# A change to a kernel

A Trainium2 kernel in Tile for eight cores. Each change is traced through the code before it is run; then its result is given, and at the end why.

## The inputs

From the reference program:

~~~python
kernel_name = 'mk_adj_resnorm_d2_adj_r2_43287d'
~~~

The reference program's inputs, by name, type and shape, before any split over the cores:

~~~text
x: bfloat16 [64, 128, 256]
adj: bfloat16 [128, 128]
L0_gnn_Wq: bfloat16 [256, 256]
L0_gnn_Wk: bfloat16 [256, 256]
L0_gnn_Wv: bfloat16 [256, 256]
L1_gnn_w_qkv: bfloat16 [256, 768]
L1_gnn_w_proj: bfloat16 [256, 256]
L1_gnn_b_proj: bfloat16 [256]
L1_gnn_ln_gamma: bfloat16 [256]
L1_gnn_ln_beta: bfloat16 [256]
~~~

## The kernel

This version passes the check below.

~~~python
import numpy as np
import ml_dtypes
from concourse import bass, libnrt, mybir
F32 = mybir.dt.float32
BF = mybir.dt.bfloat16
ALU = mybir.AluOpType
ACTF = mybir.ActivationFunctionType
NB = 8
NP = 4
D = 256
H = 8
HD = 32
EPS = 1e-5
NEG = -1e30
PE, ACT, DVE, POOL = "PE", "ACT", "DVE", "POOL"
LETTER = {"P": PE, "A": ACT, "D": DVE, "O": POOL}
COL = 0.5
SLACK = 0.15
OFFS = (0.0,3.0,6.0,9.0)
SHOW = True
POOLB = (2, 2, 2, 0)
SAFE = 3600.0 * HD / (D * D)
GOFF = 8.0
BETAP = (False, False, False, False)
LNA = (False, False, False, False)
LNB = (True, True, True, True)
ROOT = (False, False, False, True)
PLAN = """
z3 tm2:D x11_0 e3_0 bbr:O r0 rn3 x11_3:O gat0 xt1c2 tt1_0 kc1:A pa1_3 f0_3 nm2 xt1 rm0 fsq0_2 adjc tm0_3:O gat4 o0 e0_0 y1_0 ve3 x10_3:O vc0 r3 nc0
fsq1_2 f1_1:D v1c2 rm2 e1_1 tt0_1 k2 tt0_0 otc1_3 n1 z2 pa0_0 vc1 on1_3 y0_0 sq0_1 sc2 grt e0_1 gat1 ot0 z1 xt12 v1c3:D e3_2 f0_0 e2_2 gabs sq0_0 warm
q2 ot0_3 zc1:A ve10_3 otc1 pj0 tt0_3 tt1_2 xt10 sq0_2 rn2 e01_3 v0 on0 ve21 nc3 sc1 av0_0 e3_1 pj0_3 em2_2:O av1_0 ve20 f1_3 r1 pa1_2 av0_2 tt1_3
pa0_2 fsq0_1 tm1 on1 sq1_3 ve11_3 tbl zc3:A rsq0 pa0_1 n3 q1 e1_0 pj1_3 qc3:A vc2:A xt2 btc y1_3 xt11 x10_2 ve11 rm3 on0_3 qc2:D n0 safe pa0_3 o3 v1
pa1_0 fsq0_3 k1 sq0_3 z0 pa1_1 f1_0:D ot1_3 xt3 sq1_0 qc1:D tm1_3:D x10_1 em2_1:D nc1 pq0_3 xt1c0:A ve21_3 f0_2:A pj1 ve1 v12 tt1_1 av0_1 mb k3 adjt
av1_3 ve0 rm1 wvt gat2 y1_1 xtc2 k0 rs2 gat3 vc3 wcc0:O on2 bt y0_3 fsq1_1 ot1 f1_2:D o1 xt1c3 av1_2 q3 e10_3 zc0:D x10_0:O wvtc y0_1 y0_2 gram nm0
e1_2 nc2 gat7 y1_2 b2 rsq2:A e11_3 xt0 r2 zc2 gmax pj2 sc3 rs av1_1 xtc0 e2_0 v11 ve10 v3 fsq1_0 ve20_3 ve12 v1c1 sq1_2 em2_0 e31_3 v2 b0 grm xt13
e0_2 ot2 xtc1:A gat5 e21_3 e30_3 em3_2:D b3 v1c0:A tt0_2 e00_3 otc0_3 em3_0 fsq1_3 av0_3 x11_1 otc0 f0_1:D rn0 qc0 xt1c1:A kc0:A x11_2 pq1_3 b1 rsq3
q0 v10 xtc3:A grow kc2 fsq0_0 nm1 wcc2:D e2_1 ve2 sq1_1 em3_1 v13 ve22 e20_3 rsq1:A n2 sc0 pr0_3 wcc1 pr1_3 o2 bsum tm0:O otc2:D rn1 gat6 kc3:D
"""
SPLIT = (False, False, False, True)
def input_shard_spec():
    return {"x": (("core_a", "core_b", "hbm"), None, None)}
class Op:
    __slots__ = ("name", "engs", "fn", "deps", "alloc", "uses", "off", "idx", "tail", "prio")
class Sched:
    def __init__(self, latency, slack):
        self.ops, self.by, self.avail = [], {}, {}
        self.latency, self.slack = latency, slack
    def ready_at(self, name, t):
        self.avail[name] = t
    def op(self, name, engs, fn, deps=(), alloc=(), uses=(), off=0.0):
        o = Op()
        o.name, o.fn, o.deps, o.alloc, o.uses, o.off = name, fn, list(deps), list(alloc), list(uses), off
        o.engs = engs if isinstance(engs, list) else [engs]
        o.idx = len(self.ops)
        self.ops.append(o)
        assert name not in self.by, name
        self.by[name] = o
    def run(self):
        readers, after = {}, {}
        for o in self.ops:
            for b in o.alloc + o.uses:
                readers[b] = readers.get(b, 0) + 1
            for d in o.deps:
                after.setdefault(d, []).append(o)
        def tail(o):
            if getattr(o, "tail", None) is None:
                o.tail = max([tail(a) for a in after.get(o.name, [])], default=0.0) + o.engs[0][1] + self.latency[o.engs[0][0]]
            return o.tail
        for o in self.ops:
            o.tail = None
        for o in self.ops:
            o.prio = o.off - tail(o)
        for at, w in enumerate(PLAN.split()):
            name, _, eng = w.partition(":")
            o = self.by[name]
            o.prio = at
            if eng:
                o.engs = [g for g in o.engs if g[0] == LETTER[eng]]
        fin, fin_eng = dict(self.avail), {}
        eng_t = {PE: 0.0, ACT: 0.0, DVE: 0.0, POOL: 0.0}
        banks = [(0.0, k) for k in range(8)]
        held, last = {}, {}
        pending = list(self.ops)
        order = []
        while pending:
            cands = []
            for o in pending:
                if any(d not in fin for d in o.deps) or len(banks) < len(o.alloc):
                    continue
                tb = max([b[0] for b in sorted(banks)[: len(o.alloc)]], default=0.0)
                best = None
                for eng, cost in o.engs:
                    t = max(eng_t[eng], tb)
                    for d in o.deps:
                        fe = fin_eng.get(d)
                        t = max(t, fin[d] + (0.06 if fe == eng else self.latency[fe]))
                    if best is None or t + cost < best[2]:
                        best = (eng, t, t + cost)
                cands.append((o, *best))
            assert cands, "no op can start: " + ", ".join(o.name for o in pending[:8])
            first = min(c[2] for c in cands) + self.slack
            o, eng, t, end = min((c for c in cands if c[2] <= first), key=lambda c: (c[0].prio, c[0].idx))
            pending.remove(o)
            eng_t[eng] = end
            fin[o.name], fin_eng[o.name] = end, eng
            banks.sort()
            for b in o.alloc:
                held[b] = banks.pop(0)[1]
            got = {b: held[b] for b in o.alloc + o.uses}
            for b in o.alloc + o.uses:
                last[b] = max(last.get(b, 0.0), end + self.latency[eng])
                readers[b] -= 1
                if readers[b] == 0:
                    banks.append((last[b], held[b]))
            order.append((t, end, eng, o, got))
        order.sort(key=lambda r: (r[0], r[3].idx))
        self.spans = {}
        for t, end, eng, o, got in order:
            for b in got:
                lo, hi, k = self.spans.get(b, (t, end, got[b]))
                self.spans[b] = (min(lo, t), max(hi, last[b]), k)
        return order
    def fill(self, order, make, cost):
        pe = [r for r in order if r[2] == PE]
        extra = []
        for a, b in zip(pe, pe[1:]):
            n = int((b[0] - a[1] - 0.25) * 0.75 / cost)
            lo, hi = a[1], b[0]
            if n < 1:
                continue
            busy = {k for l, h, k in self.spans.values() if l - 0.3 < hi and h + 0.3 > lo}
            free = [k for k in range(8) if k not in busy]
            if not free:
                continue
            o = Op()
            o.name, o.alloc, o.idx, o.fn = f"fill{len(extra)}", [f"fill{len(extra)}"], -1, None
            o.fn = make(o.name, n)
            extra.append((a[1] + 0.01, a[1] + n * cost, PE, o, {o.name: free[0]}))
        order += extra
        order.sort(key=lambda r: (r[0], r[3].idx))
def kernel(tc, ins, outs):
    nc = tc.nc
    out = outs[0]
    consts = np.concatenate([np.eye(128), np.kron(np.eye(4), np.ones((HD, 1)))], axis=1)
    const_d = nc.inline_tensor(consts.astype(np.float32).astype(ml_dtypes.bfloat16), name="consts")
    with (
        tc.sbuf_pool(name="cst", bufs=1) as cst,
        tc.psum_pool(name="ps", bufs=1) as pp,
    ):
        x_sb = [cst.tile([128, 2, D], BF, name=f"x_sb{p}") for p in range(NP)]
        xv = ins["x"].rearrange("b n d -> n b d")
        cst_sb = cst.tile([128, 132], BF, name="cst_sb")
        ident, hind = cst_sb[:, 0:128], cst_sb[:, 128:132]
        wq = cst.tile([128, 2, D], BF, name="wq")
        wk_ = cst.tile([128, 2, D], BF, name="wk_")
        wv = cst.tile([128, 2, D], BF, name="wv")
        wqkv = cst.tile([128, 2, 3 * D], BF, name="wqkv")
        wpr = cst.tile([128, 2, D], BF, name="wpr")
        adj = cst.tile([128, 128], BF, name="adj_sb")
        gam = cst.tile([128, D], BF, name="gam")
        betar = cst.tile([128, D], BF, name="betar")
        brow = cst.tile([128, D], BF, name="brow")
        nc.sync.dma_start(out=wq[:], in_=ins["L0_gnn_Wq"].rearrange("(t p) d -> p t d", p=128))
        nc.scalar.dma_start(out=wk_[:], in_=ins["L0_gnn_Wk"].rearrange("(t p) d -> p t d", p=128))
        nc.sync.dma_start(out=x_sb[0][:], in_=xv[:, 0:2, :])
        nc.scalar.dma_start(out=cst_sb[:], in_=const_d[:, :])
        nc.sync.dma_start(out=x_sb[1][:], in_=xv[:, 2:4, :])
        nc.scalar.dma_start(out=wv[:], in_=ins["L0_gnn_Wv"].rearrange("(t p) d -> p t d", p=128))
        nc.sync.dma_start(out=adj[:], in_=ins["adj"][:, :])
        nc.scalar.dma_start(out=wqkv[:], in_=ins["L1_gnn_w_qkv"].rearrange("(t p) d -> p t d", p=128))
        nc.sync.dma_start(out=x_sb[2][:], in_=xv[:, 4:6, :])
        nc.sync.dma_start(out=wpr[:], in_=ins["L1_gnn_w_proj"].rearrange("(t p) d -> p t d", p=128))
        nc.sync.dma_start(out=brow[:], in_=ins["L1_gnn_b_proj"][:].unsqueeze(0).broadcast_to([128, D]))
        nc.sync.dma_start(out=gam[:], in_=ins["L1_gnn_ln_gamma"][:].unsqueeze(0).broadcast_to([128, D]))
        nc.sync.dma_start(out=betar[:], in_=ins["L1_gnn_ln_beta"][:].unsqueeze(0).broadcast_to([128, D]))
        nc.sync.dma_start(out=x_sb[3][:], in_=xv[:, 6:8, :])
        epsc = cst.tile([128, 1], F32, name="epsc")
        dumm = cst.tile([1, 1], F32, name="dumm")
        nc.vector.memset(epsc[:], EPS)
        neghalf = cst.tile([128, 2], F32, name="neghalf")
        avg = cst.tile([128, 128], BF, name="avg")
        ones_col = cst.tile([128, 1], BF, name="ones_col")
        warm = cst.tile([128, 512], BF, name="warm")
        nc.vector.memset(warm[:], 0.0)
        nc.vector.memset(neghalf[:], -0.5)
        nc.vector.memset(avg[:], 1.0 / 128)
        nc.vector.memset(ones_col[:], 1.0)
        v1 = [cst.tile([128, 2, H, 33], BF, name=f"v1_{p}") for p in range(NP)]
        for p in range(NP):
            nc.gpsimd.memset(v1[p][:, :, :, 32:33], 1.0)
        bt = cst.tile([128, 2, D], BF, name="bt")
        wvt = cst.tile([128, 2, D], BF, name="wvt")
        mb = cst.tile([128, 128], BF, name="mb")
        wcc = cst.tile([128, 2, D], BF, name="wcc")
        bcc = cst.tile([128, D], BF, name="bcc")
        rs = cst.tile([128, 2], F32, name="rs")
        rb = cst.tile([128, 1], F32, name="rb")
        jw = cst.tile([128, D], BF, name="jw")
        outc = [cst.tile([128, 2, D], BF, name=f"outc{p}") for p in range(NP)]
        lat = {PE: 0.2, ACT: 0.2, DVE: 0.15, POOL: 0.1, None: 0.0}
        S = Sched(lat, SLACK)
        for name, t in dict(wq=3.6, wk=4.0, x0=4.2, ident=4.4, x1=4.8, wv=5.1, adj=5.4, wqkv=6.9, x2=7.2, wpr=7.6, brow=7.8, gam=8.0, beta=8.2, x3=8.6).items():
            S.ready_at(name, t)
        P = {}
        tiles = {}
        def sb(name, shape, dt=BF):
            if name not in tiles:
                tiles[name] = cst.tile(shape, dt, name=name)
            return tiles[name]
        def f32b(b):
            return P[b]
        def copy(eng, o, i):
            if eng == ACT:
                nc.scalar.copy(o, i)
            else:
                nc.vector.tensor_copy(o, i)
        def cols(n, k=1):
            return n * COL / 1000 + 0.02 * k
        CP32 = [(ACT, 0.478), (DVE, 0.598)]
        CP16 = [(DVE, 0.331), (ACT, 0.478)]
        def f_warm(e):
            for _ in range(8):
                nc.tensor.matmul(P["w"][:], lhsT=warm[:, 0:128], rhs=warm[:], start=True, stop=True)
        S.op("warm", (PE, 4.0), f_warm, alloc=["w"])
        def f_bt(e):
            for dt_ in range(2):
                for t in range(2):
                    nc.tensor.matmul(P["bt"][:, dt_ * 256:(dt_ + 1) * 256], lhsT=wq[:, t, dt_ * 128:(dt_ + 1) * 128], rhs=wk_[:, t, :], start=(t == 0), stop=(t == 1))
        S.op("bt", (PE, cols(1024)), f_bt, deps=["wq", "wk"], alloc=["bt"])
        S.op("btc", (ACT, 0.478), lambda e: copy(e, bt[:].rearrange("p t d -> p (t d)"), P["bt"][:]), deps=["bt"], uses=["bt"])
        def f_wvt(e):
            pst = P["wvt"].bitcast16()
            for t in range(2):
                for dt_ in range(2):
                    nc.tensor.transpose(pst[:, dt_ * 256 + t * 128: dt_ * 256 + (t + 1) * 128], wv[:, t, dt_ * 128:(dt_ + 1) * 128], ident)
        S.op("wvt", (PE, cols(512)), f_wvt, deps=["wv", "ident"], alloc=["wvt"])
        S.op("wvtc", CP16, lambda e: copy(e, wvt[:].rearrange("p t d -> p (t d)"), P["wvt"].bitcast16()[:]), deps=["wvt"], uses=["wvt"])
        adjt = cst.tile([128, 128], BF, name="adjt")
        def f_adj(e):
            nc.tensor.transpose(P["adj"].bitcast16()[:, 0:128], adj[:], ident)
        S.op("adjt", (PE, cols(128)), f_adj, deps=["adj", "ident"], alloc=["adj"])
        S.op("mb", (DVE, 0.131), lambda e: nc.vector.tensor_scalar(mb[:], P["adj"].bitcast16()[:, 0:128], 0.0, NEG, op0=ALU.is_equal, op1=ALU.mult), deps=["adjt"], uses=["adj"])
        gabs = cst.tile([128, 4, 128], BF, name="gabs")
        growb = cst.tile([128, 2], BF, name="growb")
        gmax = cst.tile([1, 2], F32, name="gmax")
        gprod = cst.tile([1, 1], F32, name="gprod")
        safe = cst.tile([1, 1], mybir.dt.int32, name="safe")
        def f_gram(e):
            for w in range(2):
                for et in range(2):
                    for t in range(2):
                        blk = wqkv[:, t, w * D + et * 128: w * D + (et + 1) * 128]
                        nc.tensor.matmul(P["gram"][:, (w * 2 + et) * 128:(w * 2 + et + 1) * 128], lhsT=blk, rhs=blk, start=(t == 0), stop=(t == 1))
        def f_gabs(e):
            nc.scalar.activation(gabs[:].rearrange("p k c -> p (k c)"), P["gram"][:], ACTF.Abs)
        def f_grow(e):
            for k in range(4):
                nc.tensor.matmul(P["grow"][:, k * 4:(k + 1) * 4], lhsT=gabs[:, k, :], rhs=hind, start=True, stop=True)
        def f_grm(e):
            nc.vector.tensor_reduce(growb[:], P["grow"][:, 0:16].rearrange("p (w c) -> p w c", w=2), axis=mybir.AxisListType.X, op=ALU.max)
        def f_grt(e):
            for w in range(2):
                nc.tensor.matmul(P["grow"][0:1, 128 + w * 128:256 + w * 128], lhsT=growb[:, w:w + 1], rhs=ident, start=True, stop=True)
        def f_gmax(e):
            nc.vector.tensor_reduce(gmax[:], P["grow"][0:1, 128:384].rearrange("p (w c) -> p w c", w=2), axis=mybir.AxisListType.X, op=ALU.max)
        def f_safe(e):
            nc.gpsimd.tensor_tensor(gprod[:], gmax[:, 0:1], gmax[:, 1:2], op=ALU.mult)
            nc.gpsimd.tensor_scalar(safe[:], gprod[:], SAFE, None, op0=ALU.is_le)
        S.op("gram", (PE, cols(1024)), f_gram, deps=["wqkv"], alloc=["gram"], off=GOFF)
        S.op("gabs", (ACT, 0.478), f_gabs, deps=["gram"], uses=["gram"], off=GOFF)
        S.op("grow", (PE, 0.16), f_grow, deps=["gabs"], alloc=["grow"], off=GOFF)
        S.op("grm", (DVE, 0.09), f_grm, deps=["grow"], uses=["grow"], off=GOFF)
        S.op("grt", (PE, 0.22), f_grt, deps=["grm"], uses=["grow"], off=GOFF)
        S.op("gmax", (DVE, 0.33), f_gmax, deps=["grt"], uses=["grow"], off=GOFF)
        S.op("safe", (POOL, 0.4), f_safe, deps=["gmax"], off=GOFF)
        S.op("adjc", (DVE, 0.131), lambda e: nc.vector.tensor_copy(adjt[:], P["adj"].bitcast16()[:, 0:128]), deps=["adjt"], uses=["adj"])
        def f_rs(e):
            g = nc.vector
            g.tensor_reduce(rs[:], wpr[:], axis=mybir.AxisListType.X, op=ALU.add)
            g.tensor_reduce(rb[:], brow[:], axis=mybir.AxisListType.X, op=ALU.add)
        def f_wcc(i):
            def f(e):
                g = nc.vector if e == DVE else nc.gpsimd
                if i < 2:
                    g.tensor_scalar(wcc[:, i, :], wpr[:, i, :], rs[:, i:i + 1], None, op0=ALU.add)
                else:
                    g.tensor_scalar(bcc[:], brow[:], rb[:], None, op0=ALU.add)
            return f
        def f_rs2(e):
            nc.gpsimd.tensor_scalar(rs[:], rs[:], -1.0 / D, None, op0=ALU.mult)
            nc.gpsimd.tensor_scalar(rb[:], rb[:], -1.0 / D, None, op0=ALU.mult)
        if any(LNB):
            bsum = cst.tile([128, 1], F32, name="bsum")
            S.op("bsum", (DVE, 0.34), lambda e: nc.vector.tensor_reduce(bsum[:], betar[:], axis=mybir.AxisListType.X, op=ALU.add), deps=["beta"])
        S.op("rs", (DVE, 0.95), f_rs, deps=["wpr", "brow"])
        S.op("rs2", (POOL, 0.3), f_rs2, deps=["rs"])
        for i in range(3):
            S.op(f"wcc{i}", [(POOL, 0.92), (DVE, 0.26)], f_wcc(i), deps=["rs2"])
        bbr = cst.tile([128, D], BF, name="bbr")
        if any(ROOT):
            S.op("bbr", [(DVE, 0.21), (POOL, 0.55)], lambda e: (nc.vector if e == DVE else nc.gpsimd).tensor_tensor(bbr[:], bcc[:], betar[:], op=ALU.add), deps=["wcc2", "beta"])
        def transposes(dst, src):
            for t in range(2):
                for i in range(2):
                    nc.tensor.transpose(dst[:, (t * 2 + i) * 128:(t * 2 + i + 1) * 128], src[:, i, t * 128:(t + 1) * 128], ident)
        keep = {}
        def pair(p):
            base = OFFS[p]
            split, root = SPLIT[p], ROOT[p]
            n = lambda s: f"{s}{p}"
            def op(name, engs, fn, deps=(), alloc=(), uses=()):
                S.op(n(name), engs, fn, deps=[d[1:] if d[0] == "=" else n(d) for d in deps], alloc=[n(a) for a in alloc], uses=[n(u) for u in uses], off=base)
            keep[p] = {}
            xT = sb(n("xT"), [128, 2, 2, 128])
            zT = sb(n("zT"), [128, 2, 2, 128])
            v0 = sb(n("v0"), [128, 2, D])
            rT = sb(n("rT"), [128, 2, 128])
            rT2 = sb(n("rT2"), [128, 2, 128])
            nsq = sb(n("nsq"), [128, 2], F32)
            rn = sb(n("rn"), [128, 2], F32)
            y0 = sb(n("y0"), [128, 2, D])
            mv = sb(n("mv"), [128, 2, 2], F32)
            st = sb(n("st"), [128, 2, 6], F32)
            ve = sb(n("ve"), [128, 2], F32)
            r0 = sb(n("r0"), [128, 2], F32)
            x1 = sb(n("x1"), [128, 2, D])
            xb = sb(n("xb"), [128, 2, D]) if BETAP[p] else None
            x1T = sb(n("x1T"), [128, 2, 2, 128])
            qT = sb(n("qT"), [128, 2, 2, 128])
            kT = sb(n("kT"), [128, 2, 2, 128])
            pexp = [sb(n(f"pexp{j}_"), [128, 4, 128]) for j in range(4)]
            rc = sb(n("rc"), [128, 2, H], F32)
            on = sb(n("on"), [128, 2, H, 32])
            oT = sb(n("oT"), [128, 2, 2, 128])
            ss = sb(n("ss"), [128, 2], F32)
            junk = sb(n("junk"), [128, 2, D])
            ve1 = sb(n("ve1"), [128, 2], F32)
            r1 = sb(n("r1"), [128, 2], F32)
            tt = sb(n("tt"), [128, 2, D])
            st2 = sb(n("st2"), [128, 2, 6], F32)
            mv2 = sb(n("mv2"), [128, 2, 2], F32)
            ve2 = sb(n("ve2"), [128, 2], F32)
            r2 = sb(n("r2"), [128, 2], F32)
            nm = sb(n("nm"), [128, 2], F32)
            ys, mn0, ss0, ve0, ts, mn2, ss2, vv2 = (sb(n(s), [128, 2], F32) for s in ("ys", "mn0", "ss0", "ve0", "ts", "mn2", "ss2", "vv2"))
            keep[p].update(qT=qT, kT=kT, pexp=pexp)
            fl = lambda t4: t4[:].rearrange("p t b n -> p (t b n)")
            PB = lambda k: P[n(k)]
            op("xt", (PE, cols(512)), lambda e: transposes(PB("bx").bitcast16(), x_sb[p]), deps=[f"=x{p}", "=ident"], alloc=["bx"])
            op("xtc", CP16, lambda e: copy(e, fl(xT), PB("bx").bitcast16()[:]), deps=["xt"], uses=["bx"])
            def f_z(e):
                pz = PB("bz")[:].rearrange("p (t c) -> p t c", t=2)
                for dt_ in range(2):
                    for t in range(2):
                        nc.tensor.matmul(pz[:, dt_, :], lhsT=bt[:, t, dt_ * 128:(dt_ + 1) * 128], rhs=xT[:, t, :, :].rearrange("p b n -> p (b n)"), start=(t == 0), stop=(t == 1))
            op("z", (PE, cols(1024)), f_z, deps=["xtc", "=btc"], alloc=["bz"])
            op("zc", CP32, lambda e: copy(e, fl(zT), PB("bz")[:]), deps=["z"], uses=["bz"])
            def f_v(e):
                pv = PB("bv")[:].rearrange("p (t c) -> p t c", t=2)
                for i in range(2):
                    for t in range(2):
                        nc.tensor.matmul(pv[:, i, :], lhsT=xT[:, t, i, :], rhs=wvt[:, t, :], start=(t == 0), stop=(t == 1))
            op("v", (PE, cols(1024)), f_v, deps=["xtc", "=wvtc"], alloc=["bv"])
            op("vc", CP32, lambda e: copy(e, v0[:].rearrange("p b d -> p (b d)"), PB("bv")[:]), deps=["v"], uses=["bv"])
            def f_r(e):
                for i in range(2):
                    for t in range(2):
                        nc.tensor.matmul(PB("br")[:, i * 128:(i + 1) * 128], lhsT=xT[:, t, i, :], rhs=zT[:, t, i, :], start=(t == 0), stop=(t == 1))
            op("r", (PE, cols(512)), f_r, deps=["zc"], alloc=["br"])
            def f_rsq(e):
                if e == ACT:
                    nc.scalar.activation(rT2[:], rT[:], ACTF.Square)
                else:
                    (nc.gpsimd if e == POOL else nc.vector).tensor_tensor(rT2[:], rT[:], rT[:], op=ALU.mult)
            op("rm", (DVE, 0.335), lambda e: nc.vector.tensor_tensor(rT[:], PB("br")[:, 0:256].rearrange("p (b n) -> p b n", b=2), adj[:].unsqueeze(1).broadcast_to([128, 2, 128]), op=ALU.mult), deps=["r", "=adj"], uses=["br"])
            op("rsq", [(POOL, 0.63), (DVE, 0.21), (ACT, 0.3)], lambda e: f_rsq(e), deps=["rm"])
            def f_n(e):
                for i in range(2):
                    nc.tensor.matmul(PB("br")[:, 256 + i:257 + i], lhsT=rT2[:, i, :], rhs=ones_col[:], start=True, stop=True)
            op("n", (PE, 0.06), f_n, deps=["rsq"], uses=["br"])
            op("nc", (DVE, 0.067), lambda e: nc.vector.tensor_copy(nsq[:], PB("br")[:, 256:258]), deps=["n"], uses=["br"])
            op("rn", (POOL, 0.67), lambda e: nc.gpsimd.tensor_tensor(rn[:], nsq[:], neghalf[:], op=ALU.pow), deps=["nc"])
            def f_o(e):
                for i in range(2):
                    nc.tensor.matmul(PB("bo")[:, i * D:(i + 1) * D], lhsT=rT[:, i, :], rhs=v0[:, i, :], start=True, stop=True)
            op("o", (PE, cols(512)), f_o, deps=["rm", "vc"], alloc=["bo"])
            def f_y(i):
                return lambda e: nc.vector.scalar_tensor_tensor(y0[:, i, :], PB("bo")[:, i * D:(i + 1) * D], rn[:, i:i + 1], x_sb[p][:, i, :], op0=ALU.mult, op1=ALU.add, accum_out=ys[:, i:i + 1] if LNA[p] else None)
            def f_b(e):
                for i in range(2):
                    nc.vector.bn_stats(st[:, i, :], y0[:, i, :])
                for i in range(2):
                    nc.vector.bn_aggr(mv[:, i, :], st[:, i, :])
                nc.vector.tensor_scalar(mv[:, :, 1], mv[:, :, 1], EPS, None, op0=ALU.add)
                nc.vector.tensor_scalar(mn0[:], mv[:, :, 0], -1.0, None, op0=ALU.mult)
            for i in range(2):
                op(f"y{i}_", (DVE, 0.396), f_y(i), deps=["o", "rn"], uses=["bo"])
            if LNA[p]:
                op("ym", [(DVE, 0.07), (POOL, 0.16)], lambda e: (nc.vector if e == DVE else nc.gpsimd).tensor_scalar(mn0[:], ys[:], -1.0 / D, None, op0=ALU.mult), deps=["y0_", "y1_"])
                for i in range(2):
                    op(f"ysq{i}_", (ACT, 0.49), lambda e, i=i: nc.scalar.activation(junk[:, i, :], y0[:, i, :], ACTF.Square, bias=mn0[:, i:i + 1], accum_out=ss0[:, i:i + 1]), deps=["ym"])
            else:
                op("b", (DVE, 1.13), f_b, deps=["y0_", "y1_"])
            def f_ve(e):
                if LNA[p]:
                    nc.gpsimd.tensor_scalar(ve0[:], ss0[:], 1.0 / D, EPS, op0=ALU.mult, op1=ALU.add)
                    nc.gpsimd.tensor_tensor(r0[:], ve0[:], neghalf[:], op=ALU.pow)
                else:
                    nc.gpsimd.tensor_tensor(r0[:], mv[:, :, 1], neghalf[:], op=ALU.pow)
            op("ve", (POOL, 0.93 if LNA[p] else 0.67), f_ve, deps=["ysq0_", "ysq1_"] if LNA[p] else ["b"])
            def f_x1(i):
                return lambda e: (nc.vector if e == DVE else nc.gpsimd).tensor_scalar(x1[:, i, :], y0[:, i, :], mn0[:, i:i + 1], r0[:, i:i + 1], op0=ALU.add, op1=ALU.mult)
            for i in range(2):
                op(f"x1{i}_", [(DVE, 0.26), (POOL, 0.54)], f_x1(i), deps=["ve"])
            op("xt1", (PE, cols(512)), lambda e: transposes(PB("by").bitcast16(), x1), deps=["x10_", "x11_"], alloc=["by"])
            if BETAP[p]:
                op("xb", (POOL, 1.11), lambda e: nc.gpsimd.tensor_tensor(xb[:], x1[:], betar[:].unsqueeze(1).broadcast_to([128, 2, D]), op=ALU.add), deps=["x10_", "x11_", "=beta"])
            op("xt1c", CP16, lambda e: copy(e, fl(x1T), PB("by").bitcast16()[:]), deps=["xt1"], uses=["by"])
            def f_qk(w, bank):
                def f(e):
                    pq = PB(bank)[:].rearrange("p (t c) -> p t c", t=2)
                    for et in range(2):
                        for t in range(2):
                            nc.tensor.matmul(pq[:, et, :], lhsT=wqkv[:, t, w * D + et * 128: w * D + (et + 1) * 128], rhs=x1T[:, t, :, :].rearrange("p b n -> p (b n)"), start=(t == 0), stop=(t == 1))
                return f
            op("q", (PE, cols(1024)), f_qk(0, "bq"), deps=["xt1c", "=wqkv"], alloc=["bq"])
            op("k", (PE, cols(1024)), f_qk(1, "bk"), deps=["xt1c", "=wqkv"], alloc=["bk"])
            op("qc", CP32, lambda e: copy(e, fl(qT), PB("bq")[:]), deps=["q"], uses=["bq"])
            op("kc", CP32, lambda e: copy(e, fl(kT), PB("bk")[:]), deps=["k"], uses=["bk"])
            def f_v1(e):
                for i in range(2):
                    for t in range(2):
                        nc.tensor.matmul(PB("bv1")[:, i * D:(i + 1) * D], lhsT=x1T[:, t, i, :], rhs=wqkv[:, t, 2 * D:3 * D], start=(t == 0), stop=(t == 1))
            op("v1", (PE, cols(1024)), f_v1, deps=["xt1c", "=wqkv"], alloc=["bv1"])
            op("v1c", CP32, lambda e: copy(e, v1[p][:, :, :, 0:32], PB("bv1")[:].rearrange("p (b h d) -> p b h d", b=2, h=H)), deps=["v1"], uses=["bv1"])
            def f_sc(e):
                for j in range(4 - POOLB[p]):
                    nc.tensor.matmul(PB(f"bs{j}_")[:].rearrange("p (c n) -> p c n", c=4), lhsT=ident, rhs=mb[:].unsqueeze(1).broadcast_to([128, 4, 128]), start=True, stop=False)
                for t in range(2):
                    for i in range(2):
                        for j in range(4):
                            c = (t * 2 + i) * 128
                            nc.tensor.matmul(PB(f"bs{j}_")[:, c:c + 128], lhsT=kT[32 * j:32 * j + 32, t, i, :], rhs=qT[32 * j:32 * j + 32, t, i, :], start=(j >= 4 - POOLB[p]), stop=(j >= 4 - POOLB[p] or (t == 1 and i == 1)))
            op("sc", (PE, cols(512 * (4 - POOLB[p])) + 0.4), f_sc, deps=["qc", "kc", "=mb"], alloc=[f"bs{j}_" for j in range(4)])
            def f_e(j, i):
                def f(e):
                    src = PB(f"bs{j}_")[:].rearrange("p (t b n) -> p t b n", t=2, b=2)
                    dst = pexp[j][:].rearrange("p (t b) n -> p t b n", t=2)
                    if i is None:
                        nc.scalar.activation(dst, src, ACTF.Exp, scale=HD ** -0.5)
                    else:
                        nc.scalar.activation(dst[:, :, i, :], src[:, :, i, :], ACTF.Exp, scale=HD ** -0.5)
                return f
            halves = (0, 1) if split else (None,)
            for i in halves:
                for j in (3, 2, 1, 0):
                    op(f"e{j}{'' if i is None else i}_", (ACT, 0.478 if i is None else 0.264), f_e(j, i), deps=["sc"], uses=[f"bs{j}_"])
            ev_ = {}
            for j in range(4):
                ev_[j] = "e"
                if j >= 4 - POOLB[p]:
                    ev_[j] = "em"
                    def f_em(e, j, i):
                        g = nc.gpsimd if e == POOL else nc.vector
                        if i is None:
                            g.tensor_tensor(pexp[j][:], pexp[j][:], adjt[:].unsqueeze(1).broadcast_to([128, 4, 128]), op=ALU.mult)
                        else:
                            v = pexp[j][:].rearrange("p (t b) n -> p t b n", t=2)[:, :, i, :]
                            g.tensor_tensor(v, v, adjt[:].unsqueeze(1).broadcast_to([128, 2, 128]), op=ALU.mult)
                    for i in halves:
                        op(f"em{j}{'' if i is None else i}_", [(POOL, 1.11), (DVE, 0.36)] if i is None else [(POOL, 0.6), (DVE, 0.22)], lambda e, j=j, i=i: f_em(e, j, i), deps=[f"e{j}{'' if i is None else i}_", "=adjc"])
            def f_av(i):
                def f(e):
                    for h in range(H):
                        nc.tensor.matmul(PB(f"ba{i}_")[:, h * 33:(h + 1) * 33], lhsT=pexp[h % 4][:, (h // 4) * 2 + i, :], rhs=v1[p][:, i, h, :], start=True, stop=True)
                return f
            def f_on(i):
                def f(e):
                    both = range(2) if i is None else [i]
                    pa = {b: PB(f"ba{b}_")[:, 0:264].rearrange("p (h c) -> p h c", h=H) for b in both}
                    for b in both:
                        nc.vector.reciprocal(rc[:, b, :].unsqueeze(2), pa[b][:, :, 32:33])
                    for b in both:
                        nc.vector.tensor_tensor(on[:, b, :, :], pa[b][:, :, 0:32], rc[:, b, :].unsqueeze(2).broadcast_to([128, H, 32]), op=ALU.mult)
                return f
            for i in range(2):
                op(f"av{i}_", (PE, 0.22), f_av(i), deps=[f"{ev_[j]}{j}{i if split else ''}_" for j in range(4)] + ["v1c"], alloc=[f"ba{i}_"])
                if split:
                    op(f"on{i}_", (DVE, 0.58), f_on(i), deps=[f"av{i}_"], uses=[f"ba{i}_"])
            if not split:
                op("on", (DVE, 0.95), f_on(None), deps=["av0_", "av1_"], uses=["ba0_", "ba1_"])
            sfx = lambda i: "" if i is None else f"{i}_"
            rng = lambda i: range(2) if i is None else [i]
            sl = lambda i: slice(0, 2) if i is None else slice(i, i + 1)
            k_ = 0.5 if split else 1.0
            onf = on[:].rearrange("p b h d -> p b (h d)")
            for hi in halves:
                def f_ot(e, hi=hi):
                    for i in rng(hi):
                        for t in range(2):
                            c = (t * 2 + i) * 128
                            nc.tensor.transpose(PB("bot" + sfx(hi)).bitcast16()[:, c:c + 128], onf[:, i, t * 128:(t + 1) * 128], ident)
                def f_otc(e, hi=hi):
                    src = PB("bot" + sfx(hi)).bitcast16()[:].rearrange("p (t b n) -> p t b n", t=2, b=2)
                    copy(e, oT[:, :, sl(hi), :], src[:, :, sl(hi), :])
                op("ot" + sfx(hi), (PE, cols(512) * k_), f_ot, deps=["on"] if hi is None else [f"on{hi}_"], alloc=["bot" + sfx(hi)])
                op("otc" + sfx(hi), CP16 if hi is None else [(DVE, 0.2), (ACT, 0.264)], f_otc, deps=["ot" + sfx(hi)], uses=["bot" + sfx(hi)])
                def f_pj(e, hi=hi):
                    bk = PB("bp" + sfx(hi))
                    w0 = 0 if hi is None else hi * D
                    nb = 2 if hi is None else 1
                    nc.tensor.matmul(bk[:, w0:w0 + nb * D].rearrange("p (b d) -> p b d", b=nb), lhsT=avg[:], rhs=bcc[:].unsqueeze(1).broadcast_to([128, nb, D]), start=True, stop=False, skip_group_check=True)
                    for i in rng(hi):
                        for t in range(2):
                            nc.tensor.matmul(bk[:, i * D:(i + 1) * D], lhsT=oT[:, t, i, :], rhs=wcc[:, t, :], start=False, stop=(t == 1), skip_group_check=True)
                op("pj" + sfx(hi), (PE, cols(1536) * k_), f_pj, deps=["otc" + sfx(hi), "=wcc0", "=wcc1", "=wcc2"], alloc=["bp" + sfx(hi)])
                def bpi(i, hi=hi):
                    return PB("bp" + sfx(hi))[:, i * D:(i + 1) * D]
                U = ["bp" + sfx(hi)]
                for i in rng(hi):
                    op(f"sq{i}_", (ACT, 0.357), lambda e, i=i, bpi=bpi: nc.scalar.activation(junk[:, i, :], bpi(i), ACTF.Square, accum_out=ss[:, i:i + 1]), deps=["pj" + sfx(hi)], uses=U)
                def f_ve1(e, hi=hi):
                    nc.gpsimd.tensor_scalar(ve1[:, sl(hi)], ss[:, sl(hi)], 1.0 / D, EPS, op0=ALU.mult, op1=ALU.add)
                    nc.gpsimd.tensor_tensor(r1[:, sl(hi)], ve1[:, sl(hi)], neghalf[:, sl(hi)], op=ALU.pow)
                def f_sd1(e, hi=hi):
                    nc.scalar.activation(r1[:, sl(hi)], ss[:, sl(hi)], ACTF.Sqrt, bias=epsc[:], scale=1.0 / D)
                if root:
                    op("ve1" + sfx(hi), (ACT, 0.25), f_sd1, deps=[f"sq{i}_" for i in rng(hi)] + ["=tbl"])
                else:
                    op("ve1" + sfx(hi), (POOL, 0.93 if hi is None else 0.76), f_ve1, deps=[f"sq{i}_" for i in rng(hi)])
                def rpi(i, hi=hi):
                    return PB(f"bf{i}_")[:, 0:D] if root else bpi(i)
                for i in rng(hi):
                    def f_tt(e, i=i, bpi=bpi):
                        if root:
                            nc.vector.reciprocal(r1[:, i:i + 1], r1[:, i:i + 1])
                        nc.vector.scalar_tensor_tensor(tt[:, i, :], bpi(i), r1[:, i:i + 1], gam[:], op0=ALU.mult, op1=ALU.mult, accum_out=ts[:, i:i + 1] if LNB[p] else None)
                    op(f"tt{i}_", (DVE, 0.6 if root else 0.396), f_tt, deps=["ve1" + sfx(hi), "=gam"], uses=U)
                    def f_pr(e, i=i, rpi=rpi):
                        nc.tensor.matmul(rpi(i), lhsT=ident, rhs=(x1 if xb is None else xb)[:, i, :], start=root, stop=not root, skip_group_check=True)
                        if xb is None:
                            nc.tensor.matmul(rpi(i), lhsT=avg[:], rhs=(bbr if root else betar)[:], start=False, stop=not root, skip_group_check=True)
                    def f_pq(e, i=i, rpi=rpi):
                        for t in range(2):
                            nc.tensor.matmul(rpi(i), lhsT=oT[:, t, i, :], rhs=wcc[:, t, :], start=False, stop=False, skip_group_check=True)
                    def f_pa(e, i=i, rpi=rpi, f_pr=f_pr):
                        if not root:
                            f_pr(e)
                        nc.tensor.matmul(rpi(i), lhsT=ident, rhs=tt[:, i, :], start=False, stop=True, skip_group_check=True)
                    if root:
                        op(f"pr{i}_", (PE, cols(512)), f_pr, deps=["x10_", "x11_", "=bbr"], alloc=[f"bf{i}_"])
                        op(f"pq{i}_", (PE, cols(512)), f_pq, deps=["otc" + sfx(hi), "=wcc0", "=wcc1", "=wcc2", f"pr{i}_"], uses=[f"bf{i}_"])
                        op(f"pa{i}_", (PE, cols(256)), f_pa, deps=[f"tt{i}_", f"pq{i}_"], uses=[f"bf{i}_"])
                    else:
                        op(f"pa{i}_", (PE, cols(512 if BETAP[p] else 768)), f_pa, deps=[f"tt{i}_", "xb" if BETAP[p] else "=beta"], uses=U)
                V = [f"bf{i}_" for i in rng(hi)] if root else U
                def f_b2(e, hi=hi, rpi=rpi):
                    for i in rng(hi):
                        nc.vector.bn_stats(st2[:, i, :], rpi(i))
                    for i in rng(hi):
                        nc.vector.bn_aggr(mv2[:, i, :], st2[:, i, :])
                    if not root:
                        nc.vector.tensor_scalar(mv2[:, sl(hi), 1], mv2[:, sl(hi), 1], EPS, None, op0=ALU.add)
                if LNB[p]:
                    op("tm" + sfx(hi), [(POOL, 0.2), (DVE, 0.13)], lambda e, hi=hi: (nc.vector if e == DVE else nc.gpsimd).tensor_scalar(mn2[:, sl(hi)], ts[:, sl(hi)], bsum[:], -1.0 / D, op0=ALU.add, op1=ALU.mult), deps=[f"tt{i}_" for i in rng(hi)] + ["=bsum"])
                    for i in rng(hi):
                        op(f"fsq{i}_", (ACT, 0.451), lambda e, i=i, rpi=rpi: nc.scalar.activation(junk[:, i, :], rpi(i), ACTF.Square, bias=mn2[:, i:i + 1], accum_out=ss2[:, i:i + 1]), deps=[f"pa{i}_", "tm" + sfx(hi)], uses=[f"bf{i}_"] if root else U)
                else:
                    op("b2" + sfx(hi), (DVE, 1.07 if hi is None else (0.55 if root else 0.65)), f_b2, deps=[f"pa{i}_" for i in rng(hi)], uses=V)
                M2 = [f"fsq{i}_" for i in rng(hi)] if LNB[p] else ["b2" + sfx(hi)]
                def mean2(i):
                    return mn2[:, i:i + 1] if LNB[p] else mv2[:, i, 0:1]
                def f_ve2(e, hi=hi):
                    if LNB[p]:
                        nc.gpsimd.tensor_scalar(vv2[:, sl(hi)], ss2[:, sl(hi)], 1.0 / D, EPS, op0=ALU.mult, op1=ALU.add)
                        nc.gpsimd.tensor_tensor(r2[:, sl(hi)], vv2[:, sl(hi)], neghalf[:, sl(hi)], op=ALU.pow)
                        return
                    nc.gpsimd.tensor_tensor(r2[:, sl(hi)], mv2[:, sl(hi), 1], neghalf[:, sl(hi)], op=ALU.pow)
                def f_sd2(e, hi=hi):
                    if LNB[p]:
                        nc.scalar.activation(r2[:, sl(hi)], ss2[:, sl(hi)], ACTF.Sqrt, bias=epsc[:], scale=1.0 / D)
                    else:
                        nc.scalar.activation(r2[:, sl(hi)], mv2[:, sl(hi), 1], ACTF.Sqrt, bias=epsc[:])
                if root:
                    op("ve2" + sfx(hi), (ACT, 0.25), f_sd2, deps=M2)
                    for i in rng(hi):
                        def f_fr(e, i=i, rpi=rpi):
                            nc.vector.reciprocal(r2[:, i:i + 1], r2[:, i:i + 1])
                            nc.vector.tensor_scalar(outc[p][:, i, :], rpi(i), mean2(i), r2[:, i:i + 1], op0=ALU.add if LNB[p] else ALU.subtract, op1=ALU.mult)
                        op(f"f{i}_", (DVE, 0.65), f_fr, deps=["ve2" + sfx(hi)], uses=[f"bf{i}_"])
                    continue
                op("ve2" + sfx(hi), (POOL, (0.93 if LNB[p] else 0.67) if hi is None else (0.76 if LNB[p] else 0.505)), f_ve2, deps=M2)
                op("nm" + sfx(hi), (DVE, 0.07), lambda e, hi=hi: nc.vector.tensor_tensor(nm[:, sl(hi)], mn2[:, sl(hi)], r2[:, sl(hi)], op=ALU.mult) if LNB[p] else nc.vector.scalar_tensor_tensor(nm[:, sl(hi)], mv2[:, sl(hi), 0], -1.0, r2[:, sl(hi)], op0=ALU.mult, op1=ALU.mult), deps=["ve2" + sfx(hi)])
                def f_fin(e, i, bpi):
                    if e == ACT:
                        nc.scalar.activation(outc[p][:, i, :], bpi(i), ACTF.Identity, bias=nm[:, i:i + 1], scale=r2[:, i:i + 1])
                    else:
                        nc.vector.tensor_scalar(outc[p][:, i, :], bpi(i), mean2(i), r2[:, i:i + 1], op0=ALU.add if LNB[p] else ALU.subtract, op1=ALU.mult)
                for i in rng(hi):
                    op(f"f{i}_", [(ACT, 0.451), (DVE, 0.45)], lambda e, i=i, bpi=bpi: f_fin(e, i, bpi), deps=["nm" + sfx(hi)], uses=U)
        ov = out.rearrange("(r q) n d -> n r q d", r=8)
        coll, sent = {}, []
        chunks = [(p, i, i + 1) for p in range(NP) for i in range(2)]
        def f_gather(k):
            p, lo, hi = chunks[k]
            def f(e):
                cc = coll["cc"]
                sent.append(k)
                for arm in tc.SwitchCoreId([mybir.EngineType.Pool, mybir.EngineType.SP], n=256):
                    rank = arm.logical % 8
                    src = int(arm) % 128
                    dst = libnrt.logical_to_physical_core_id(arm.logical - rank, arm.node_id_4)
                    pa = libnrt.PhysicalAddress.from_phys(dst, node_id=arm.node_id_4)
                    if rank:
                        cc.remote_dma(ev[k][:, rank], outc[p][:, lo:hi, :], remote_sem=cc.sems[k], pid=pa.pnc, routing_id=pa.rid, dma_engine_mask=libnrt.get_dma_mask_from_physical(src, dst), local_sem=cc.sems[len(chunks)])
                        if len(sent) == len(chunks):
                            cc.wait_inc(cc.sems[len(chunks)], len(chunks) * libnrt.get_dma_mask_from_physical(src, dst).bit_count(), acquire_for_writing=[o_[:] for o_ in outc], block_collective=True)
                    else:
                        cc.wait_entry_barrier(synchronizes=[ev[k][:]])
                        inc = sum(libnrt.get_dma_mask_from_physical(libnrt.logical_to_physical_core_id(arm.logical + r, arm.node_id_4), src).bit_count() for r in range(1, 8))
                        cc.wait_inc(cc.sems[k], inc, acquire=[ev[k][:]])
                        nc.sync.dma_start(out=ov[:, 0, 2 * p + lo:2 * p + hi, :], in_=outc[p][:, lo:hi, :])
                        for i in range(lo, hi):
                            nc.sync.dma_start(out=ov[:, 1:8, 2 * p + i, :], in_=ev[k][:, 1:8, i - lo, :])
            return f
        if any(ROOT):
            S.op("tbl", (ACT, 1.35), lambda e: nc.scalar.activation(dumm[:], epsc[0:1, :], ACTF.Sqrt), deps=[f"e{j}{h}_{p}" for p in range(NP) for j in range(4) for h in (("0", "1") if SPLIT[p] else ("",))])
        for p in range(NP):
            pair(p)
        ev = [cst.tile([128, 8, hi - lo, D], BF, name=f"ev{k}") for k, (p, lo, hi) in enumerate(chunks)]
        for k, (p, lo, hi) in enumerate(chunks):
            S.op(f"gat{k}", (POOL, 0.4), f_gather(k), deps=[f"f{i}_{p}" for i in range(lo, hi)], off=OFFS[p])
        order = S.run()
        def f_fill(name, n):
            def f(e):
                for _ in range(n):
                    nc.tensor.matmul(P[name][:], lhsT=warm[:, 0:128], rhs=warm[:], start=True, stop=True)
            return f
        S.fill(order, f_fill, 0.26)
        class Bank:
            def __init__(self, tile):
                self.tile = tile
            def __getitem__(self, k):
                return self.tile[k]
            def bitcast16(self):
                return self.tile
        with tc.collective(replica_groups=[list(range(8))], shared_outs=[e[:] for e in ev], sems=len(chunks) + 1, alternate_barrier_sems=True) as cc, tc.manual_schedule():
            coll["cc"] = cc
            for t, end, eng, o, got in order:
                for b in o.alloc:
                    is16 = b.startswith(("bx", "by", "bot", "wvt", "adj"))
                    P[b] = Bank(pp.tile([128, 512], BF if is16 else F32, tag=f"bank{got[b]}", name=f"ps_{b}"))
                id0 = nc.next_id() if SHOW else 0
                o.fn(eng)
                if SHOW:
                    print("OPID", o.name, eng, round(t, 3), round(end, 3), id0, nc.next_id())
        mbn = cst.tile([128, 128], BF, name="mbn")
        mx = cst.tile([128, 4], F32, name="mx")
        pn = cst.tile([128, 4, 128], BF, name="pn")
        evx = cst.tile([128, 8, NP * 2, D], BF, name="evx")
        outx = cst.tile([128, NP * 2, D], BF, name="outx")
        rv = nc.values_load(safe[:], min_val=0, max_val=1)
        with tc.If(rv < 1):
            def bank(k, dt=F32):
                return pp.tile([128, 512], dt, tag=f"bank{k}", name=f"fb{nc.next_id()}")
            nc.vector.tensor_scalar(mbn[:], adj[:], 0.0, NEG, op0=ALU.is_equal, op1=ALU.mult)
            for p in range(NP):
                qT, kT, pexp = keep[p]["qT"], keep[p]["kT"], keep[p]["pexp"]
                for j in range(4):
                    sc = bank(j)
                    nc.tensor.matmul(sc[:].rearrange("p (c n) -> p c n", c=4), lhsT=ident, rhs=mbn[:].unsqueeze(1).broadcast_to([128, 4, 128]), start=True, stop=False)
                    for t in range(2):
                        for i in range(2):
                            c = (t * 2 + i) * 128
                            nc.tensor.matmul(sc[:, c:c + 128], lhsT=qT[32 * j:32 * j + 32, t, i, :], rhs=kT[32 * j:32 * j + 32, t, i, :], start=False, stop=(t == 1 and i == 1))
                    nc.vector.tensor_reduce(mx[:], sc[:].rearrange("p (c n) -> p c n", c=4), axis=mybir.AxisListType.X, op=ALU.max)
                    nc.vector.tensor_scalar(mx[:], mx[:], -(HD ** -0.5), None, op0=ALU.mult)
                    for c in range(4):
                        nc.scalar.activation(pn[:, c, :], sc[:, c * 128:(c + 1) * 128], ACTF.Exp, bias=mx[:, c:c + 1], scale=HD ** -0.5)
                    pt = bank(4 + j, BF)
                    for c in range(4):
                        nc.tensor.transpose(pt[:, c * 128:(c + 1) * 128], pn[:, c, :], ident)
                    nc.vector.tensor_copy(pexp[j][:].rearrange("p c n -> p (c n)"), pt[:])
                started, slot = False, 0
                for o in S.ops:
                    if o.name == f"av0_{p}":
                        started = True
                    if not started or o.name.startswith("gat"):
                        continue
                    if o.name.endswith(str(p)):
                        for b in o.alloc:
                            P[b] = Bank(bank(slot % 8, BF if b.startswith("bot") else F32))
                            slot += 1
                        o.fn(o.engs[0][0])
                        if o.name.startswith("f1_"):
                            break
                nc.vector.tensor_copy(outx[:, 2 * p:2 * p + 2, :], outc[p][:])
            with tc.collective(replica_groups=[list(range(8))], shared_outs=[evx[:]], sems=1, alternate_barrier_sems=True) as cx:
                inc = cx.remote_dma_broadcast_einops(evx[:], outx[:], remote_sem=cx.sems[0], repeat="R p b f -> S p R b f")
                cx.wait_inc(cx.sems[0], inc, acquire=[evx[:]])
            for r in range(8):
                nc.sync.dma_start(out=ov[:, r, :, :], in_=evx[:, r, :, :])
        if SHOW:
            print("MAKESPAN", max(r[1] for r in order), {e: sum(r[1] - r[0] for r in order if r[2] == e) for e in (PE, ACT, DVE, POOL)})
~~~

## The check

Each version is built for the chip and then run in the instruction-level simulator with its race detector on. The run must end, and the outputs must be finite and agree with the reference within bounds. A version can fail by a data race, a semaphore race, a deadlock, NaN or inf, wrong values, a read of memory that it has not written, or a refusal by the build. The simulator fills memory that was never written with NaN and refuses most reads of bytes that still belong to an earlier tile. Tile gives a tile its slot at its first write; tiles of one tag take their slots in the order in which the code first writes them, while other ready work may be reordered; a deadlock over slots is found when the kernel is built.

## Change 1, to the kernel above

~~~diff
--- before.py
+++ after.py
@@ -26,17 +26,18 @@
 LNB = (True, True, True, True)
 ROOT = (False, False, False, True)
 PLAN = """
-z3 tm2:D x11_0 e3_0 bbr:O r0 rn3 x11_3:O gat0 xt1c2 tt1_0 kc1:A pa1_3 f0_3 nm2 xt1 rm0 fsq0_2 adjc tm0_3:O gat4 o0 e0_0 y1_0 ve3 x10_3:O vc0 r3 nc0
-fsq1_2 f1_1:D v1c2 rm2 e1_1 tt0_1 k2 tt0_0 otc1_3 n1 z2 pa0_0 vc1 on1_3 y0_0 sq0_1 sc2 grt e0_1 gat1 ot0 z1 xt12 v1c3:D e3_2 f0_0 e2_2 gabs sq0_0 warm
-q2 ot0_3 zc1:A ve10_3 otc1 pj0 tt0_3 tt1_2 xt10 sq0_2 rn2 e01_3 v0 on0 ve21 nc3 sc1 av0_0 e3_1 pj0_3 em2_2:O av1_0 ve20 f1_3 r1 pa1_2 av0_2 tt1_3
-pa0_2 fsq0_1 tm1 on1 sq1_3 ve11_3 tbl zc3:A rsq0 pa0_1 n3 q1 e1_0 pj1_3 qc3:A vc2:A xt2 btc y1_3 xt11 x10_2 ve11 rm3 on0_3 qc2:D n0 safe pa0_3 o3 v1
-pa1_0 fsq0_3 k1 sq0_3 z0 pa1_1 f1_0:D ot1_3 xt3 sq1_0 qc1:D tm1_3:D x10_1 em2_1:D nc1 pq0_3 xt1c0:A ve21_3 f0_2:A pj1 ve1 v12 tt1_1 av0_1 mb k3 adjt
-av1_3 ve0 rm1 wvt gat2 y1_1 xtc2 k0 rs2 gat3 vc3 wcc0:O on2 bt y0_3 fsq1_1 ot1 f1_2:D o1 xt1c3 av1_2 q3 e10_3 zc0:D x10_0:O wvtc y0_1 y0_2 gram nm0
-e1_2 nc2 gat7 y1_2 b2 rsq2:A e11_3 xt0 r2 zc2 gmax pj2 sc3 rs av1_1 xtc0 e2_0 v11 ve10 v3 fsq1_0 ve20_3 ve12 v1c1 sq1_2 em2_0 e31_3 v2 b0 grm xt13
-e0_2 ot2 xtc1:A gat5 e21_3 e30_3 em3_2:D b3 v1c0:A tt0_2 e00_3 otc0_3 em3_0 fsq1_3 av0_3 x11_1 otc0 f0_1:D rn0 qc0 xt1c1:A kc0:A x11_2 pq1_3 b1 rsq3
-q0 v10 xtc3:A grow kc2 fsq0_0 nm1 wcc2:D e2_1 ve2 sq1_1 em3_1 v13 ve22 e20_3 rsq1:A n2 sc0 pr0_3 wcc1 pr1_3 o2 bsum tm0:O otc2:D rn1 gat6 kc3:D
+fsq0_0 tt1_1 av0_0 tm1 nm0 av1_2 tt1_2 sc0 qc1 pa1_3 ve21_3 e2_0 fsq1_0 vc0 sq1_1 tt0_3 xt11 xt1c2 e10_2 sc2 tt0_0 sq0_1 gat5 tt1_0 z3 em3_0:D q2 rm3
+rsq0:D ot1 zc0:A ve21 y1_0 pj1_3 zc1:A gat4 pa1_1 tm1_3:O on0 grm e00_2 nm0_2 y0_0 grow fsq0_3 nc0 ve10_3 rm2 av0_3 rm1 adjt n2 xt1c0 v2 z0 k2 zc2:A
+otc1_2 rsq2:A sq1_2 av1_0 vc3:A sc1 e0_0 e11_3 e20_2 em30_2:O nm1 wvtc:D xt12 rn3 y1_2 qc3:A fsq1_1 e31_2 fsq0_1 e31_3 ve20_3 n0 gat6 sq1_0 e30_2 k0
+rn0 otc0 on1_3 fsq1_2 pa0_3 z1 q0 n3 x11_3:O r0 pj0 x10_1:D bt v10 sq1_3 av1_1 e1_1 vc1 rm0 f1_3 kc1:A pj0_3 gat0 rs2 v1c2:A on1 e1_0 ve11_2 qc0 xtc2
+nm1_2 tm0 y1_3 pj0_2 q3 av1_3 e2_1 xt1 pa0_1 xt10 pa0_0 n1 ot1_3 x11_1:O e21_2 pq1_3 otc0_2:D nc1 tm0_2:D kc0:A e21_3 pj1_2 b0 fsq1_3 ve10 em2_0:O
+ot1_2 on0_2 vc2 ot0_3 xtc1 xt0 f0_3 ve1 rsq3:A f0_0 e01_3 kc2:D ve11 ot0_2 f0_1 adjc zc3:A o2 v12 wcc2:O o0 e3_1 av0_1 f1_0:D ve20_2 z2 ve10_2 pa1_0
+em3_1:O e20_3 ve11_3 o3 x10_0 r3 sq0_0 ve2 y0_2 f1_1:D rn2 e0_1 ot0 otc1_3:D otc0_3 tt0_1 e01_2 qc2 y0_1 nc2 y0_3 v3 pq0_3 ve3 x10_3 on0_3 e3_0 q1
+em21_2 r2 xt1c1:A k1 nc3 x11_0:O x11_2 e00_3 b2 v0 b1 r1 pa1_2 y1_1 e11_2 xt1c3:D pj1 f1_2:D tm1_2:O av0_2 ve21_2 em20_2 tt0_2 f0_2 rn1 btc ve0 xt3
+x10_2:D k3 e30_3 em31_2:D warm sq0_3 rsq1:A e10_3 xt2 wcc1 ve20 kc3:A grt gmax sc3 wvt pa0_2 wcc0 b3 otc1 v1 gabs v11 gram mb on1_2 v1c1:A bbr:O sq0_2
+safe tt1_3 xt13 gat3 tm0_3 v13 o1 pr1_3 fsq0_2 xtc0:D v1c0:A gat2 xtc3 em2_1 tbl gat7 pr0_3 rs v1c3:D gat1 bsum
 """
-SPLIT = (False, False, False, True)
+SPLIT = (False, False, True, True)
 def input_shard_spec():
     return {"x": (("core_a", "core_b", "hbm"), None, None)}
 class Op:
~~~

### Trace

**Step 1. The hunk, no judgement.**
- `PLAN` is replaced. It sets each op's `prio` and sometimes pins its engine. It therefore changes issue order, bank choice (tags `bank0` to `bank7`, one buffer each) and the fill matmuls.
- `SPLIT` becomes `(False, False, True, True)`. For p=2 this gives `halves = (0, 1)`: ops `e{j}{i}_2`, `em{j}{i}_2`, `on{i}_2`, `ot{i}_2`, `pj{i}_2`, `ve1{i}_2`, `tm{i}_2`, `ve2{i}_2`, `nm{i}_2`, and PSUM names `bot0_2`, `bot1_2`, `bp0_2`, `bp1_2` instead of `bot2`, `bp2`.
- Pair 2 is now split with `ROOT[2] = False`. Pair 3, the only earlier split pair, has `ROOT[3] = True`. Pair 2 also has `POOLB[2] = 2`, where pair 3 has 0.

**Step 2. Do all plan words name ops?** `o = self.by[name]` raises on an unknown name. The unsplit names of pair 2 (`on2`, `ot2`, `otc2`, `pj2`, `tm2`, `nm2`, `ve22`, `ve12`, `e3_2`, `em2_2`) would be the dangerous ones. None appears in the new text; the split forms such as `em30_2:O`, `tm0_2:D`, `otc0_2:D` and `ve20_2` do. The pins ask for engines in the lists: `em` has POOL and DVE, `tm` has POOL and DVE, `f1_2:D` has ACT and DVE. No refusal comes from here.

**Step 3. Can the list scheduler run out of banks?** A held bank must drain without needing another one, or the banks it needs must still come free from the rest. `bp0_2` runs pj, sq, ve1, tt, pa, fsq, f with no new alloc in between. `ba0_2` is now freed by `on0_2` alone, which is easier than before. `bp{i}_3` waits on `tbl`, which needs every `sc`, and each `sc` needs four banks. Pair 3 holds at most `bp0`, `bp1`, `bf0`, `bf1`, which leaves four that drain. The exact simulated times are not formed here.

**Step 4. The new split mask, `em{j}{i}_2`.** `v = pexp[j][:].rearrange("p (t b) n -> p t b n", t=2)[:, :, i, :]` is [128, 2, 128], and `adjt` is broadcast to the same shape. Both operands are SBUF, so POOL and DVE are legal. For i=0 it touches columns c=0 and 2, for i=1 columns 1 and 3. `av{i}` reads `pexp[h % 4][:, (h // 4) * 2 + i, :]`, the same columns. Its deps resolve to `e0{i}_`, `e1{i}_`, `em2{i}_`, `em3{i}_`. This agrees.

**Step 5. Transposes and projection of a half.** `ot0_2` writes c=0 and 256 of `bot0_2`, and `otc0_2` reads only `src[:, :, 0:1, :]`. `bot0_2` starts with "bot", so its tile is BF. `pj0_2` opens `bp0_2` columns 0:256 with `start=True` and adds two matmuls there. `pj1_2` does the same in `bp1_2` at columns 256:512. Every byte read by `sq{i}_2` is written.

**Step 6. Which bank do the closures of a half address?** `def bpi(i, hi=hi)` freezes hi as a default. `sq`, `tt` and the final op take `bpi=bpi`, so they are frozen too. Then:

`def rpi(i, hi=hi): return PB(f"bf{i}_")[:, 0:D] if root else bpi(i)`

Here `bpi` is a free variable of `pair`, looked up when `rpi` is called. All ops run after `pair` returns, when `bpi` is the one made for hi=1. With an unsplit pair there is only one `bpi`; with root the branch is never taken. Pair 2 is the first to meet it:
- `rpi(0)` from the hi=0 trip gives `PB("bp1_")[:, 0:256]`.
- `rpi(1)` gives `PB("bp1_")[:, 256:512]`, as intended.

So `pa0_2` writes, and `fsq0_2` reads, bank `bp1_2`, although both declare `uses=["bp0_"]`.

**Step 7. Effect in the main schedule.** `P["bp1_2"]` exists only once `pj1_2` is emitted. `pa0_2` follows `pj0_2` by sq, ve1 and tt, about 2 µs, so `pj1_2` is probably emitted first; otherwise there is a KeyError. If it comes first, its `start=True` has cleared the bits of the whole 2 KiB bank (the Trainium skill, "PSUM — Partial Sum Buffer"). The `start=False` matmuls on columns 0:256 then overwrite with x1 + beta + tt. `f0_2` uses its frozen `bpi` and reads `bp0_2`, which holds only the bare projection. The half `outc[2][:, 0, :]` would be finite and wrong.

**Step 8. Effect in the fallback, which is emitted at build whether or not it is taken.** Inside `tc.If(rv < 1)` the loop walks `S.ops` in creation order. For p=2 that is av0, on0, av1, on1, then the whole hi=0 chain (`ot0_`, `otc0_`, `pj0_`, ... `pa0_`, ... `f0_`), and only then `ot1_` and `pj1_`. `P[b] = Bank(bank(...))` rebinds a name at its alloc op. When `pa0_2` is emitted, `bp0_2` has been rebound, but `bp1_2` has not, because `pj1_2` comes later. `P["bp1_2"]` is still the tile of the main schedule, in some tag `bank{k}`.

**Step 9. Can that old tile still have its slot?** The pool has `bufs=1`. Before this point the fallback has already written new tiles of all eight tags: for p=0 `bank(j)` covers 0 to 3 and `bank(4 + j)` covers 4 to 7, with later rounds for p=1 and p=2. The first new `bank{k}` tile needs the old `bp1_2` tile released. Tile's release depends on all accessors, and these now include the fallback's `pa0_2` and `fsq0_2`. `pa0_2` needs `tt0_2`, hence the fallback `bp0_2` and av tiles and the rewritten `pexp`, which come from tiles that wait for that very slot. Any later main-schedule tile of `bank{k}` must also be written before the If, yet it would wait for an instruction inside it. The wait is a cycle on any assignment of k.

**Step 10. Remaining places.** `evx`, the gathers and the semaphore counts keep their text: `f0_2` and `f1_2` still feed `gat4` and `gat5`. `mn2`, `ss2`, `vv2` and `r2` are sliced by `sl(hi)`, and each half is written before it is read.

**Step 11. Weighing.** The late-bound `bpi` in `rpi` is the one cause. Wrong values would need the program to run. Before that, the build meets a slot cycle in the fallback, independent of timing. A KeyError would come earlier only if the plan places `pa0_2` ahead of `pj1_2`, which is less likely. The forecast is a deadlock over PSUM slots found at build, with wrong values as the next candidate.

Verdict before the run: it deadlocks (chance of passing: 4 in 100).

### Result

The version deadlocked.

~~~text
concourse.bass_interp.DeadlockException: Deadlock detected!
Tile fb4763_4764 (needed by I-4765, InstMatmult from kernel.py::513) is waiting for a slot of tag 'bank3' of pool 'ps' (bufs=1); all of that tag's slots are held by fb4712_4713.
Tile fb4791_4792 (needed by I-4793, InstMatmult from kernel.py::672) is waiting for a slot of tag 'bank0' of pool 'ps' (bufs=1); all of that tag's slots are held by fb4732_4733.
Tile fb4811_4812 (needed by I-4813, InstMatmult from kernel.py::672) is waiting for a slot of tag 'bank1' of pool 'ps' (bufs=1); all of that tag's slots are held by fb4742_4743.
Tile fb4705_4706 (needed by I-4707, InstMatmult from kernel.py::683) is waiting for a slot of tag 'bank6' of pool 'ps' (bufs=1); all of that tag's slots are held by ps_bp1_2_2054.
If the tiles on a line above must be live at the same time, raise bufs= for their tag or give some of them another tag.
Core 0, ins I-4708, InstMatmult from kernel.py::683 deadlocked waiting for instruction I-4707, InstMatmult from kernel.py::683 to start in instruction I-4708
Core 0, ins I-4709, InstMatmult from kernel.py::683 deadlocked waiting for instruction I-4708, InstMatmult from kernel.py::683 to start in instruction I-4709
Core 0, ins I-4711, InstTensorCopy from kernel.py::684 deadlocked waiting for instruction I-4708, InstMatmult from kernel.py::683 to complete in instruction I-4711
Core 0, ins I-4711, InstTensorCopy from kernel.py::684 deadlocked waiting for instruction I-4709, InstMatmult from kernel.py::683 to complete in instruction I-4711
Core 0, ins I-4711, InstTensorCopy from kernel.py::684 deadlocked waiting for instruction I-4707, InstMatmult 
~~~

## Trying a fix

Steps 6, 8 and 9 found it: bank6, needed by fb4705_4706, is held by ps_bp1_2_2054, the main-schedule tile that the fallback's pa0_2 still addresses. `rpi` must freeze its own half's `bpi`, as sq, tt and the final op do.

~~~diff
--- before.py
+++ after.py
@@ -530,5 +530,5 @@
                 else:
                     op("ve1" + sfx(hi), (POOL, 0.93 if hi is None else 0.76), f_ve1, deps=[f"sq{i}_" for i in rng(hi)])
-                def rpi(i, hi=hi):
+                def rpi(i, hi=hi, bpi=bpi):
                     return PB(f"bf{i}_")[:, 0:D] if root else bpi(i)
                 for i in rng(hi):
~~~

With `bpi` bound at definition, pa0_2 and fsq0_2 address bp0_2 in both the main schedule and the fallback, where pj0_2 has just rebound it. No old tile then stays live into the If, and the declared uses match the accesses. f_fin and mean2 are also looked up late, but neither depends on the half. The remaining risk is a race or slot cycle of the new plan that the build fault hid; the list scheduler already accounts for these banks. Chance of passing: 88 in 100.

The patched version passed the check.

The pass confirms that binding `bpi` in `rpi` removes the slot cycle, and it shows no second fault on the paths that were run; it does not show on which path each half was exercised, and the patched version was not run on a chip. The patch cures the fault for the check. It adds no wait and gives up no part of the change: `PLAN` and `SPLIT` stay. The printed code shows no other place to mend.

## Why change 1 failed

The rule is Python's late binding together with `bufs=1`, both read from the code: a name redefined by a loop gives every later call the last trip's function, and a one-slot tag cannot take a new tile while a use of the old one is still to come. Before the change the only split pair had root, so `rpi` never called `bpi` across halves.

On a chip. The build stops while the instructions are being ordered, so no program exists and nothing reaches a chip.

The trace in hindsight. Steps 6, 8 and 9 decided it, and they hold. The message settles the k of step 9 as 6. It also settles the doubt in step 7: the main schedule was emitted without a KeyError, so `pj1_2` came ahead of `pa0_2`. The wrong values of step 7 were not run, since the build stopped first; in the patched version `pa0_2` adds into `bp0_2`, which `f0_2` reads. Step 3 left the bank times unformed; the patched version keeps the same `PLAN` and `SPLIT` and passes, so that doubt closes as well.

To carry over. When a flag makes a loop in a kernel generator run more than once, check each closure called later for names redefined by that loop, including closures reached through another closure. Then check what a rebinding table such as `P` holds in every place that replays the ops.
